# Reordering of the per-tile software pipeline on the scalar, vector and tensor engines in the attention and feed-forward loops

A Trainium2 kernel in raw Bass, reviewed for correctness before it was run.

## The reference

~~~python
import numpy as np
import jax
import jax.numpy as jnp
def _softmax(x, axis=-1):
    return jax.nn.softmax(x, axis=axis)
def _gelu(x):
    return jax.nn.gelu(x, approximate=True)
def _silu(x):
    return jax.nn.silu(x)
def _sigmoid(x):
    return jax.nn.sigmoid(x)
def _layernorm(x, axis=-1, eps=1e-05):
    m = jnp.mean(x, axis=axis, keepdims=True)
    v = jnp.var(x, axis=axis, keepdims=True)
    return (x - m) / jnp.sqrt(v + eps)
def _scatter_add(tgt, idx, src, axis=0):
    return tgt.at[idx].add(src)
def _segment_sum(src, seg, n):
    return jax.ops.segment_sum(src, seg, n)
kernel_name = 'mk_xattn_ffn_d1_seqx_r4_0668e9'
def setup_inputs(seed: int=0):
    np.random.seed(seed)
    _w = jnp.asarray
    def _rec_inputs():
        import jax
        import jax.numpy as jnp
        _rk = jax.random.key(seed)
        x = 7.22e-05 + 1 * jax.random.normal(jax.random.fold_in(_rk, 1), (2, 1024, 256), jnp.float32)
        _lenS = 1024 - jax.random.randint(jax.random.fold_in(_rk, 7), (2,), 0, max(1, 1024 // 4) + 1, jnp.int32)
        _lenS2 = 77 - jax.random.randint(jax.random.fold_in(_rk, 8), (2,), 0, max(1, 77 // 4) + 1, jnp.int32)
        _ctx_768P = jax.random.normal(jax.random.fold_in(_rk, 11), (2, 16, 192), jnp.float32)
        _ctx_768c = jax.random.dirichlet(jax.random.fold_in(_rk, 511), 0.3 * jnp.ones((16,), jnp.float32), (2, 77))
        _ctx_768t = jnp.einsum('bsk,bkd->bsd', _ctx_768c, _ctx_768P)
        _ctx_768t = _ctx_768t * jax.lax.rsqrt(jnp.mean(jnp.square(_ctx_768t)) + 1e-12) * 0.953939
        ctx_768 = -0.000191848 + 0.999787 * (_ctx_768t + 0.3 * jax.random.normal(jax.random.fold_in(_rk, 611), (2, 77, 192), jnp.float32))
        return (x, ctx_768)
    x, ctx_768 = _rec_inputs()
    def _L0_xattn_setup():
        import jax, jax.numpy as jnp
        import numpy as np
        HEADS = 8
        DIM_HEAD = 64
        SCALE = DIM_HEAD ** (-0.5)
        key = jax.random.key(seed)
        ks = jax.random.split(key, 7)
        B, Nq, Nc = (4, 512, 512)
        Dq, Dc = (256, 192)
        inner = HEADS * DIM_HEAD
        x = jax.random.normal(ks[0], (B, Nq, Dq), dtype=jnp.float32)
        context = jax.random.normal(ks[1], (B, Nc, Dc), dtype=jnp.float32)
        Wq = jax.random.normal(ks[2], (Dq, inner), dtype=jnp.float32) * Dq ** (-0.5)
        Wk = jax.random.normal(ks[3], (Dc, inner), dtype=jnp.float32) * Dc ** (-0.5)
        Wv = jax.random.normal(ks[4], (Dc, inner), dtype=jnp.float32) * Dc ** (-0.5)
        Wo = jax.random.normal(ks[5], (inner, Dq), dtype=jnp.float32) * inner ** (-0.5)
        bo = jax.random.normal(ks[6], (Dq,), dtype=jnp.float32) * 0.01
        return {'x': x, 'context': context, 'Wq': Wq, 'Wk': Wk, 'Wv': Wv, 'Wo': Wo, 'bo': bo}
    _L0_xattn_all = _L0_xattn_setup()
    _L0_xattn_in = {k: v for k, v in _L0_xattn_all.items() if k in ('Wq', 'Wk', 'Wv', 'Wo', 'bo')}
    del _L0_xattn_all
    def _L0_ffn_setup():
        import jax, jax.numpy as jnp
        import numpy as np
        EPS = 1e-05
        def act_quant(x):
            scale = 127.0 / jnp.clip(jnp.max(jnp.abs(x), axis=-1, keepdims=True), EPS, None)
            q = jnp.clip(jnp.round(x * scale), -128.0, 127.0) / scale
            return x + jax.lax.stop_gradient(q - x)
        def weight_quant(w):
            scale = 1.0 / jnp.clip(jnp.mean(jnp.abs(w)), EPS, None)
            q = jnp.clip(jnp.round(w * scale), -1.0, 1.0) / scale
            return w + jax.lax.stop_gradient(q - w)
        def bitlinear(x, w):
            return act_quant(x) @ weight_quant(w).T
        key = jax.random.key(seed)
        k1, k2, k3, k4 = jax.random.split(key, 4)
        H, I = (256, 1024)
        B, S = (4, 1024)
        init = 0.02
        x = jax.random.normal(k1, (B, S, H), dtype=jnp.float32)
        w_gate = jax.random.normal(k2, (I, H), dtype=jnp.float32) * init
        w_up = jax.random.normal(k3, (I, H), dtype=jnp.float32) * init
        w_down = jax.random.normal(k4, (H, I), dtype=jnp.float32) * init
        return {'x': x, 'w_gate': w_gate, 'w_up': w_up, 'w_down': w_down}
    _L0_ffn_all = _L0_ffn_setup()
    _L0_ffn_in = {k: v for k, v in _L0_ffn_all.items() if k in ('w_gate', 'w_up', 'w_down')}
    del _L0_ffn_all
    return {'x': x, 'ctx_768': ctx_768, 'L0_xattn_Wq': _L0_xattn_in['Wq'], 'L0_xattn_Wk': _L0_xattn_in['Wk'], 'L0_xattn_Wv': _L0_xattn_in['Wv'], 'L0_xattn_Wo': _L0_xattn_in['Wo'], 'L0_xattn_bo': _L0_xattn_in['bo'], 'L0_ffn_w_gate': _L0_ffn_in['w_gate'], 'L0_ffn_w_up': _L0_ffn_in['w_up'], 'L0_ffn_w_down': _L0_ffn_in['w_down']}
def reference(x, ctx_768, L0_xattn_Wq, L0_xattn_Wk, L0_xattn_Wv, L0_xattn_Wo, L0_xattn_bo, L0_ffn_w_gate, L0_ffn_w_up, L0_ffn_w_down):
    import jax
    import jax.numpy as jnp
    def _L0_xattn_ref(x, context, Wq, Wk, Wv, Wo, bo):
        import jax, jax.numpy as jnp
        import numpy as np
        HEADS = 8
        DIM_HEAD = 64
        SCALE = DIM_HEAD ** (-0.5)
        B, Nq, _ = x.shape
        q = (x @ Wq).reshape(B, Nq, HEADS, DIM_HEAD)
        k = (context @ Wk).reshape(B, context.shape[1], HEADS, DIM_HEAD)
        v = (context @ Wv).reshape(B, context.shape[1], HEADS, DIM_HEAD)
        sim = jnp.einsum('bihd,bjhd->bhij', q, k) * SCALE
        attn = jax.nn.softmax(sim, axis=-1)
        out = jnp.einsum('bhij,bjhd->bihd', attn, v)
        out = out.reshape(B, Nq, HEADS * DIM_HEAD)
        return out @ Wo + bo
    def _L0_ffn_ref(x, w_gate, w_up, w_down):
        import jax, jax.numpy as jnp
        import numpy as np
        EPS = 1e-05
        def act_quant(x):
            scale = 127.0 / jnp.clip(jnp.max(jnp.abs(x), axis=-1, keepdims=True), EPS, None)
            q = jnp.clip(jnp.round(x * scale), -128.0, 127.0) / scale
            return x + jax.lax.stop_gradient(q - x)
        def weight_quant(w):
            scale = 1.0 / jnp.clip(jnp.mean(jnp.abs(w)), EPS, None)
            q = jnp.clip(jnp.round(w * scale), -1.0, 1.0) / scale
            return w + jax.lax.stop_gradient(q - w)
        def bitlinear(x, w):
            return act_quant(x) @ weight_quant(w).T
        g = bitlinear(x, w_gate)
        u = bitlinear(x, w_up)
        h = jnp.square(jax.nn.relu(g)) * u
        return bitlinear(h, w_down)
    x = x + _L0_xattn_ref(_layernorm(x, axis=-1), ctx_768, L0_xattn_Wq, L0_xattn_Wk, L0_xattn_Wv, L0_xattn_Wo, L0_xattn_bo)
    x = x + _L0_ffn_ref(_layernorm(x, axis=-1), L0_ffn_w_gate, L0_ffn_w_up, L0_ffn_w_down)
    return x
_drawn_inputs = setup_inputs
def setup_inputs(seed=0):
    import zlib
    import numpy as np
    out = dict(_drawn_inputs(seed))
    spreads = {}
    factors = {'L0_xattn_bo': 6.197, 'L0_ffn_w_gate': 5.979, 'L0_ffn_w_up': 4.379, 'L0_ffn_w_down': 4.385}
    for name, (base, spread) in spreads.items():
        noise = np.random.default_rng([zlib.crc32(name.encode()), seed]).standard_normal(out[name].shape)
        drawn = base * np.exp(spread * noise) if base else spread * noise
        out[name] = jnp.asarray(drawn.astype(out[name].dtype))
    for name, factor in factors.items():
        out[name] = (out[name] * factor).astype(out[name].dtype)
    return out
~~~

## The kernel before

This version passed the check below.

Parts that the change does not touch are left out, as marked.

~~~python
from contextlib import ExitStack
import concourse.bass as bass
from concourse import mybir
F32 = mybir.dt.float32
F32R = mybir.dt.float32r
F16 = mybir.dt.float16
BF16 = mybir.dt.bfloat16
ALU = mybir.AluOpType
ACT = mybir.ActivationFunctionType
AX_X = mybir.AxisListType.X
P = 128
B, S, D = 2, 1024, 256
CTX, DC = 77, 192
H, DH = 8, 64
INNER = H * DH
FF = 1024
PER_BATCH = S // P
TILES = B * PER_BATCH
KD = D // P
KC = 2
PC = DC // KC
HC = INNER // P
ROWS = H * CTX
HALF = ROWS // 2
PT = 5
PAD = PT * P
KF = FF // P
HF = FF // 2
LN_EPS = 1e-5
Q_EPS = 1e-5
SCALE = DH ** -0.5
QMAX = 127.0
F16_ZERO = 1536.0
MAGIC = float(2 ** 23 + 0x6600)
ROUND = float(3 * 2 ** 22)
XG = 4
NG = TILES // XG
WCH = 6
WC = 1024
WARM_UP = 9
def build(nc, x, ctx_t, wq_t, wk, wv, wo, bo, wg_t, wu_t, wd_t, out):
    with ExitStack() as stack:
        def sb(name, shape, dt=F32):
            return stack.enter_context(nc.sbuf_tensor(name, shape, dt))
        def sem(name):
            return stack.enter_context(nc.semaphore(name))
# ... lines 47 to 110 left out
        bank = [stack.enter_context(nc.psum_tensor(f"bank{n}", [P, 512], F32)) for n in range(8)]
        xt_ps = bank[6][:, 0:KD * P].rearrange("p (k q) -> p k q", k=KD)
        pt_ps = (bank[4][:, 0:3 * P], bank[5][:, 0:2 * P])
        PT_CUT = (slice(0, 3), slice(3, PT))
# ... lines 115 to 129 left out
        xt_done, xt_hi_done, xt_lo_done = sem("xt_done"), sem("xt_hi_done"), sem("xt_lo_done")
        scores_done, max_done, exp_done = sem("scores_done"), sem("max_done"), sem("exp_done")
        inv_done, probs_done = sem("inv_done"), sem("probs_done")
        pt_done, pt_hi_done, pt_lo_done = sem("pt_done"), sem("pt_hi_done"), sem("pt_lo_done")
        attn_done, x1_done = sem("attn_done"), sem("x1_done")
# ... lines 135 to 148 left out
        IG = XG // B
# ... lines 150 to 153 left out
        AG = 4 * KD
        def v_place(c):
            return bank[4 + c // 2][:, (c % 2) * B * CTX:(c % 2 + 1) * B * CTX]
        BW_GROUPS = [(b, kt, min(2, PT - kt), bank[(7, 4, 5)[kt // 2]]) for b in range(B) for kt in range(0, PT, 2)]
        BG = len(BW_GROUPS) // B
        def after(t, n):
            return not isinstance(t, int) or t >= n
        def inside(t):
            return not isinstance(t, int) or 0 <= t < TILES
        @block.sync
        def _(sp):
# ... lines 165 to 184 left out
        def _(pool):
# ... lines 186 to 204 left out
            def normalise(t, u):
# ... lines 206 to 208 left out
                pool.tensor_tensor(probs[:, u, 0:ROWS].rearrange("p (h j) -> p h j", h=H),
                                   expd[:, u, :].rearrange("p (h j) -> p h j", h=H),
                                   inv_sum[:, u, :].unsqueeze(2).to_broadcast([P, H, CTX]),
                                   ALU.mult).then_inc(probs_done, 1)
            def centre(t, u):
                one = bass.ds(t, 1)
# ... lines 215 to 220 left out
                tiles = slice(half * PER_BATCH, (half + 1) * PER_BATCH)
                pool.wait_ge(ve2_done, (half + 1) * PER_BATCH)
                pool.tensor_tensor(rstd2[:, tiles], var_eps2[:, tiles], minus_half[:, tiles],
                                   ALU.pow).then_inc(rstd2_done, 1)
            for g in range(NG - 1):
                invert_std(g)
            normalise(0, 0)
            normalise(1, 1)
            invert_std(NG - 1)
            with pool.Fori(1, PER_BATCH - 1) as pair:
                t = 2 * pair
                for u in range(2):
                    normalise(t + u, u)
                    centre(t + u - 2, u)
            invert_std2(0)
            for t in range(TILES - 2, TILES + 2):
                if t < TILES:
                    normalise(t, t % 2)
                centre(t - 2, t % 2)
            invert_std2(1)
            def round_h(t, u):
                pool.wait_ge(hmul_done, t + 1)
                if after(t, 2):
                    pool.wait_ge(ht_done, t - 1)
                pool.sem_inc(pool_waited, 1)
                pool.tensor_scalar(h_rounded[:, u, :], h_sb[:, u, :], h_mul[:, u:u + 1], MAGIC, ALU.mult,
                                   ALU.add).then_inc(hr_done, 1)
            round_h(0, 0)
            round_h(1, 1)
            with pool.Fori(1, PER_BATCH) as pair:
                round_h(2 * pair, 0)
                round_h(2 * pair + 1, 1)
        @block.scalar
        def _(act):
            act.dma_start(ctx_sb[:, :, :], ctx_t.rearrange("(c p) n -> p c n", p=PC)).then_inc(kq_in, 16)
            act.dma_start(wv_sb[:, :, :], wv.rearrange("(c p) n -> p c n", p=PC)).then_inc(vo_in, 16)
            act.dma_start(wo_sb[:, :, :], wo.rearrange("(c p) n -> p c n", p=P)).then_inc(vo_in, 16)
            act.dma_start(bo_sb[:, :], bo.rearrange("(a n) -> a n", a=1)).then_inc(vo_in, 16)
            def split_xt(t, u):
                act.wait_ge(xt_done, t + 1)
                act.activation(xt_hi[:, u, :, :], xt_ps, ACT.Copy).then_inc(xt_hi_done, 1)
            def split_pt(t):
                for n in range(2):
                    act.wait_ge(pt_done, 2 * t + n + 1)
                    act.activation(pt_hi[:, PT_CUT[n], :], pt_ps[n].rearrange("p (k q) -> p k q", q=P),
                                   ACT.Copy).then_inc(pt_hi_done, 1)
            def exps(t, u):
                act.wait_ge(max_done, t + 1)
                if after(t, 2):
                    act.wait_ge(probs_done, t - 1)
                for h in range(H):
                    ps = bank[2 * u + h // (H // 2)]
                    col = (h % (H // 2)) * CTX
                    last = act.activation(expd[:, u, h * CTX:(h + 1) * CTX], ps[:, col:col + CTX], ACT.Exp,
                                          bias=neg_max[:, u, h:h + 1], accum_out=exp_sum[:, u, h:h + 1])
                last.then_inc(exp_done, 1)
            def split_bw(b):
                for n in range(b * BG, (b + 1) * BG):
                    _, kt, count, ps = BW_GROUPS[n]
                    act.wait_ge(bw_done, n + 1)
                    act.activation(bw_hi[:, b, kt:kt + count, :],
                                   ps[:, 0:count * D].rearrange("p (k d) -> p k d", k=count),
                                   ACT.Copy).then_inc(bw_hi_done, 1)
            def sum_w(n):
                act.wait_ge(w_in[n], 16)
                if n:
                    act.wait_ge(w_abs_done, n)
                act.activation(w_abs[:, :], w_sb[:, 2 * n:2 * n + 2, :].rearrange("p c n -> p (c n)"),
                               ACT.Abs, accum_out=w_sum[:, n:n + 1]).then_inc(w_abs_done, 1)
            def round_w(n):
                act.activation(w_sb[:, bass.ds(n, 1), :], w_sb[:, bass.ds(n, 1), :], ACT.Identity,
                               bias=w_tmp[:, 1:2], scale=w_scale[:, bass.ds(n, 1)]).then_inc(w_rounded, 1)
            def step(t, u):
                split_pt(t)
                if inside(t + 4):
                    split_xt(t + 4, u)
                if inside(t + 2):
                    exps(t + 2, u)
            act.wait_ge(k_done, 1)
            act.activation(kv_t[:, 0:3, :], bank[6][:, 0:3 * B * CTX].rearrange("p (c n) -> p c n", c=3),
                           ACT.Copy).then_inc(k_copied, 1)
            act.activation(kv_t[:, 3, :], bank[7][:, 0:B * CTX], ACT.Copy).then_inc(k_copied, 1)
            for g in range(AG):
                c, ps, heads = a_place(g)
                act.wait_ge(a_done, g + 1)
                act.activation(a_hi[:, :, c, :].rearrange("p b (h j) -> p h b j", h=H)[:, heads],
                               ps[:, 0:2 * B * CTX].rearrange("p (h b j) -> p h b j", h=2, b=B),
                               ACT.Copy, scale=SCALE).then_inc(a_hi_done, 1)
            split_xt(0, 0)
            act.wait_ge(v_done, 1)
            act.wait_ge(v_zeroed, 1)
            for c in range(2):
                for e in range(2):
                    col = (2 * CTX - P) * c + e * CTX
                    act.activation(v_diag[e * DH:(e + 1) * DH, :, c, col:col + CTX],
                                   v_place(c)[e * DH:(e + 1) * DH, :].rearrange("p (b j) -> p b j", b=B),
                                   ACT.Copy).then_inc(v_copied, 1)
            split_xt(1, 1)
            split_xt(2, 0)
            exps(0, 0)
            split_bw(0)
            sum_w(0)
            split_xt(3, 1)
            exps(1, 1)
            split_bw(1)
            sum_w(1)
            step(0, 0)
            sum_w(2)
            step(1, 1)
            act.wait_ge(w_scaled, 1)
            round_w(0)
            with act.Fori(1, PER_BATCH - 2) as pair:
                step(2 * pair, 0)
                step(2 * pair + 1, 1)
                round_w(pair)
            def gate_relu(t, f):
                act.wait_ge(gate_up_done, 2 * t + f + 1)
                if after(t, 1):
                    act.wait_ge(square_done, 2 * t + f - 1)
                act.activation(g_relu[:, f, :], bank[2 * f][:, :], ACT.Relu).then_inc(relu_done, 1)
            def gate_square(t, f):
                act.wait_ge(relu_done, 2 * t + f + 1)
                if after(t, 1):
                    act.wait_ge(h_done, 2 * t + f - 1)
                act.activation(g_sq[:, f, :], g_relu[:, f, :], ACT.Square).then_inc(square_done, 1)
            def copy_ht(t, u):
                act.wait_ge(ht_done, t + 1)
                if after(t, 2):
                    act.wait_ge(down_done, t - 1)
                act.activation(hq_t[:, u, :, :].rearrange("p k q -> p (k q)"), ht_ps[u], ACT.Copy,
                               bias=-F16_ZERO).then_inc(ht_copied, 1)
            def copy_xqt(t, u):
                act.wait_ge(xqt_done, t + 1)
                if after(t, 2):
                    act.wait_ge(gate_up_done, 2 * t - 2)
                act.activation(xq_t[:, u, :, :].rearrange("p k q -> p (k q)"), xq_ps, ACT.Copy,
                               bias=-F16_ZERO).then_inc(xqt_copied, 1)
            def ff_step(t, u):
                if inside(t + 2):
                    gate_relu(t + 2, 0)
                if inside(t):
                    copy_ht(t, u)
                if inside(t + 2):
                    gate_square(t + 2, 0)
                    gate_relu(t + 2, 1)
                if inside(t + 3):
                    copy_xqt(t + 3, 1 - u)
                if inside(t + 2):
                    gate_square(t + 2, 1)
            for t in range(TILES - 4, TILES):
                step(t, t % 2)
                if t == TILES - 2:
                    ff_step(-3, 1)
            for t in range(-2, 2):
                ff_step(t, t % 2)
            with act.Fori(1, PER_BATCH - 2) as pair:
                ff_step(2 * pair, 0)
                ff_step(2 * pair + 1, 1)
            for t in range(TILES - 4, TILES):
                ff_step(t, t % 2)
        @block.vector
        def _(dve):
            def ln_stats(g):
                dve.wait_ge(x_in[g], 16 * B)
                for t in range(g * XG, (g + 1) * XG):
                    dve.bn_stats(stats[:, t, :], x_sb[:, t, :]).then_inc(stats_done, 1)
                for t in range(g * XG, (g + 1) * XG):
                    dve.wait_ge(stats_done, t + 1)
                    dve.bn_aggr(mv[:, t, :], stats[:, t, :]).then_inc(mv_done, 1)
                dve.wait_ge(mv_done, (g + 1) * XG)
                dve.tensor_scalar(var_eps[:, g * XG:(g + 1) * XG], mv[:, g * XG:(g + 1) * XG, 1], LN_EPS, None,
                                  ALU.add).then_inc(ve_done, 1)
            def normalise_x(t, u):
                one = bass.ds(t, 1)
                if after(t, 2):
                    dve.wait_ge(xt_done, t - 1)
                dve.tensor_scalar(xn_sb[:, u, :].unsqueeze(1), x_sb[:, one, :],
                                  mv[:, one, 0:1].rearrange("p a b -> p (a b)"), rstd[:, one],
                                  ALU.subtract, ALU.mult).then_inc(xn_done, 1)
            def split_xt(t, u):
                dve.wait_ge(xt_hi_done, t + 1)
                dve.tensor_tensor(xt_lo[:, u, :, :], xt_ps, xt_hi[:, u, :, :].bitcast(F32),
                                  ALU.subtract).then_inc(xt_lo_done, 1)
            def score_max(t, u):
                dve.wait_ge(scores_done, t + 1)
                if after(t, 2):
                    dve.wait_ge(exp_done, t - 1)
                for n in range(2):
                    last = dve.tensor_reduce(neg_max[:, u, n * H // 2:(n + 1) * H // 2],
                                             bank[2 * u + n][:, 0:HALF].rearrange("p (h j) -> p h j", j=CTX),
                                             AX_X, ALU.max, negate=True)
                last.then_inc(max_done, 1)
            def invert(t, u):
                dve.wait_ge(exp_done, t + 1)
                dve.reciprocal(inv_sum[:, u, :], exp_sum[:, u, :]).then_inc(inv_done, 1)
            def split_pt(t):
                for n in range(2):
                    dve.wait_ge(pt_hi_done, 2 * t + n + 1)
                    dve.tensor_tensor(pt_lo[:, PT_CUT[n], :], pt_ps[n].rearrange("p (k q) -> p k q", q=P),
                                      pt_hi[:, PT_CUT[n], :].bitcast(F32), ALU.subtract).then_inc(pt_lo_done, 1)
            def split_bw(b):
                for n in range(b * BG, (b + 1) * BG):
                    _, kt, count, ps = BW_GROUPS[n]
                    dve.wait_ge(bw_hi_done, n + 1)
                    dve.tensor_tensor(bw_lo[:, b, kt:kt + count, :].rearrange("p k d -> p (k d)"), ps[:, 0:count * D],
                                      bw_hi[:, b, kt:kt + count, :].rearrange("p k d -> p (k d)").bitcast(F32),
                                      ALU.subtract).then_inc(bw_lo_done, 1)
            def residual(t, u):
                one = bass.ds(t, 1)
                dve.wait_ge(attn_done, t + 1)
                dve.tensor_tensor(x_sb[:, one, :], x_sb[:, one, :], bank[7][:, 0:D].unsqueeze(1),
                                  ALU.add).then_inc(x1_done, 1)
            def residual_stats(t, u):
                dve.wait_ge(x1_done, t + 1)
                dve.sem_inc(dve_waited, 1)
                dve.bn_stats(stats2[:, u, :].unsqueeze(1), x_sb[:, bass.ds(t, 1), :]).then_inc(stats2_done, 1)
            def aggregate(t, u):
                dve.wait_ge(stats2_done, t + 1)
                if after(t, 2):
                    dve.wait_ge(xc_done, t - 1)
                dve.sem_inc(dve_waited, 1)
                dve.bn_aggr(mv2[:, u, :], stats2[:, u, :]).then_inc(agg2_done, 1)
            def add_eps(t, u):
                dve.wait_ge(agg2_done, t + 1)
                dve.tensor_scalar(var_eps2[:, bass.ds(t, 1)], mv2[:, u, 1:2], LN_EPS, None,
                                  ALU.add).then_inc(ve2_done, 1)
            def magnitude(t):
                one = bass.ds(t, 1)
                dve.wait_ge(xc_done, t + 1)
                dve.tensor_reduce(x_amax[:, one], xc_sb[:, one, :], AX_X, ALU.max,
                                  apply_absolute_value=True).then_inc(xamax_done, 1)
            def clip_w(n):
                one = bass.ds(n, 1)
                dve.wait_ge(w_rounded, n + 1)
                dve.tensor_scalar(w_q[:, one, :], w_sb[:, one, :], ROUND, 1.0, ALU.subtract,
                                  ALU.min).then_inc(w_clipped, 1)
            def clip_w_below(n):
                one = bass.ds(n, 1)
                dve.wait_ge(w_clipped, n + 1)
                dve.tensor_scalar(w_q[:, one, :], w_q[:, one, :], -1.0, None, ALU.max).then_inc(w_quantised, 1)
            def step(t, u):
                if inside(t + 4):
                    normalise_x(t + 4, u)
                if inside(t + 1):
                    invert(t + 1, 1 - u)
                if inside(t):
                    split_pt(t)
                if after(t, 1):
                    residual(t - 1, 1 - u)
                if inside(t + 4):
                    split_xt(t + 4, u)
                if after(t, 1):
                    residual_stats(t - 1, 1 - u)
                if after(t, 2):
                    magnitude(t - 2)
                if after(t, 1):
                    aggregate(t - 1, 1 - u)
                if inside(t + 3):
                    score_max(t + 3, 1 - u)
                if after(t, 1):
                    add_eps(t - 1, 1 - u)
            def quantiser_x(half):
                tiles = slice(half * PER_BATCH, (half + 1) * PER_BATCH)
                base = 8 * half
                dve.wait_ge(xamax_done, (half + 1) * PER_BATCH)
                dve.wait_ge(rstd2_done, half + 1)
                dve.tensor_tensor(x_step[:, tiles], x_amax[:, tiles], rstd2[:, tiles], ALU.mult).then_inc(xcoef, 1)
                dve.wait_ge(xcoef, base + 1)
                dve.tensor_scalar(x_step[:, tiles], x_step[:, tiles], Q_EPS, None, ALU.max).then_inc(xcoef, 1)
                dve.wait_ge(xcoef, base + 2)
                dve.reciprocal(x_inv[:, tiles], x_step[:, tiles]).then_inc(xcoef, 1)
                dve.tensor_tensor(x_step2[:, tiles], x_step[:, tiles], x_step[:, tiles], ALU.mult).then_inc(xcoef, 1)
                dve.wait_ge(xcoef, base + 4)
                dve.scalar_tensor_tensor(x_mul[:, tiles], x_inv[:, tiles], QMAX, rstd2[:, tiles], ALU.mult,
                                         ALU.mult).then_inc(xcoef, 1)
                dve.scalar_tensor_tensor(h_unit[:, tiles], x_step2[:, tiles], w_gain[:, 0:1], x_step[:, tiles],
                                         ALU.mult, ALU.mult).then_inc(xcoef, 1)
                dve.wait_ge(xcoef, base + 6)
                dve.reciprocal(x_inv[:, tiles], h_unit[:, tiles]).then_inc(xcoef, 1)
                dve.tensor_scalar(h_unit_down[:, tiles], h_unit[:, tiles], w_mean[:, 2:3], None,
                                  ALU.mult).then_inc(xcoef, 1)
                dve.wait_ge(xcoef, base + 8)
                dve.tensor_scalar(h_least[:, tiles], x_inv[:, tiles], Q_EPS, None, ALU.mult).then_inc(least_done, 1)
                dve.wait_ge(least_done, half + 1)
            ln_stats(0)
            dve.wait_ge(rstd_done, 1)
            normalise_x(0, 0)
            for g in range(AG):
                c, ps, heads = a_place(g)
                hi, lo = (m[:, :, c, :].rearrange("p b (h j) -> p b h j", h=H)[:, :, heads] for m in (a_hi, a_lo))
                dve.wait_ge(a_hi_done, g + 1)
                for b in range(B):
                    last = dve.scalar_tensor_tensor(
                        lo[:, b], ps[:, 0:2 * B * CTX].rearrange("p (h b j) -> p b h j", h=2, b=B)[:, b],
                        SCALE, hi[:, b].bitcast(F32), ALU.mult, ALU.subtract)
                last.then_inc(a_lo_done, 1)
            split_xt(0, 0)
            dve.wait_ge(v_done, 1)
            dve.wait_ge(v_zeroed, 1)
            for c in range(2, HC):
                for e in range(2):
                    col = (2 * CTX - P) * c + e * CTX
                    dve.tensor_copy(v_diag[e * DH:(e + 1) * DH, :, c, col:col + CTX],
                                    v_place(c)[e * DH:(e + 1) * DH, :].rearrange("p (b j) -> p b j", b=B)
# ... lines 525 to 544 left out
                              ALU.mult).then_inc(w_consts, 1)
            dve.wait_ge(w_consts, 5)
            dve.tensor_scalar(w_gain[:, 0:1], w_tmp[:, 0:1], w_mean[:, 1:2], None, ALU.mult).then_inc(w_scaled, 1)
            dve.wait_ge(rstd_done, NG)
            with dve.Fori(1, PER_BATCH - 2) as pair:
                step(2 * pair, 0)
                clip_w(pair - 1)
                step(2 * pair + 1, 1)
                clip_w_below(pair - 1)
            def round_x(t, u):
                one = bass.ds(t, 1)
                if after(t, 2):
                    dve.wait_ge(xqt_done, t - 1)
                dve.tensor_scalar(x_rounded[:, u, :].unsqueeze(1), xc_sb[:, one, :], x_mul[:, one], MAGIC, ALU.mult,
                                  ALU.add).then_inc(xr_done, 1)
            def gated(t, u, f):
                dve.wait_ge(square_done, 2 * t + f + 1)
                if f == 0 and after(t, 2):
                    dve.wait_ge(hr_done, t - 1)
                dve.tensor_tensor(h_sb[:, u, f * HF:(f + 1) * HF], bank[2 * f + 1][:, :], g_sq[:, f, :],
                                  ALU.mult).then_inc(h_done, 1)
            def magnitude_h(t, u):
                dve.wait_ge(h_done, 2 * t + 2)
                dve.tensor_reduce(h_amax[:, u:u + 1], h_sb[:, u, :], AX_X, ALU.max,
                                  apply_absolute_value=True).then_inc(hamax_done, 1)
            def step_h(t, u):
                dve.wait_ge(hamax_done, t + 1)
                dve.tensor_scalar(h_step[:, u:u + 1], h_amax[:, u:u + 1], h_least[:, bass.ds(t, 1)], 1.0 / QMAX,
                                  ALU.max, ALU.mult).then_inc(hstep_done, 1)
            def invert_step_h(t, u):
                dve.wait_ge(hstep_done, t + 1)
                if after(t, 2):
                    dve.wait_ge(hr_done, t - 1)
                dve.reciprocal(h_mul[:, u:u + 1], h_step[:, u:u + 1]).then_inc(hmul_done, 1)
            def unit_y(t, u):
                dve.tensor_scalar(y_unit[:, bass.ds(t, 1)], h_step[:, u:u + 1], h_unit_down[:, bass.ds(t, 1)], None,
                                  ALU.mult).then_inc(yunit_done, 1)
            def finish(t, u):
                one = bass.ds(t, 1)
                dve.wait_ge(yunit_done, t + 1)
                dve.wait_ge(down_done, t + 1)
                dve.scalar_tensor_tensor(x_sb[:, one, :], bank[7][:, 0:D].unsqueeze(1), y_unit[:, one],
                                         x_sb[:, one, :], ALU.mult, ALU.add).then_inc(y_done, 1)
            def ff_step(t, u):
                if inside(t + 1) and after(t, -1):
                    gated(t + 1, 1 - u, 1)
                    magnitude_h(t + 1, 1 - u)
                if after(t, 2):
                    finish(t - 2, u)
                if inside(t + 1) and after(t, -1):
                    step_h(t + 1, 1 - u)
                if inside(t + 4):
                    round_x(t + 4, u)
                if inside(t + 1) and after(t, -1):
                    invert_step_h(t + 1, 1 - u)
                if inside(t + 2):
                    gated(t + 2, u, 0)
                if inside(t + 1) and after(t, -1):
                    unit_y(t + 1, 1 - u)
            for t in range(TILES - 4, TILES):
                step(t, t % 2)
                if t == TILES - 4:
                    clip_w(WCH - 1)
                    clip_w_below(WCH - 1)
                if t == TILES - 3:
                    quantiser_x(0)
                    round_x(0, 0)
                if t == TILES - 2:
                    ff_step(-3, 1)
            last_u = (TILES - 1) % 2
            residual(TILES - 1, last_u)
            residual_stats(TILES - 1, last_u)
            magnitude(TILES - 2)
            aggregate(TILES - 1, last_u)
            add_eps(TILES - 1, last_u)
            ff_step(-2, 0)
            magnitude(TILES - 1)
            quantiser_x(1)
            for t in range(-1, 2):
                ff_step(t, t % 2)
            with dve.Fori(1, PER_BATCH - 2) as pair:
                ff_step(2 * pair, 0)
                ff_step(2 * pair + 1, 1)
            for t in range(TILES - 4, TILES):
                ff_step(t, t % 2)
            for t in range(TILES - 2, TILES):
                finish(t, t % 2)
        @block.tensor
        def _(pe):
            W2 = B * CTX
            def project(w, places, done):
                for c in range(HC):
                    for k in range(KC):
                        last = pe.matmul(places[c], w[:, k, c * P:(c + 1) * P], ctx_sb[:, k, :],
                                         start=(k == 0), stop=(k == KC - 1))
                last.then_inc(done, 1)
            def project_values(b):
                for n in range(b * BG, (b + 1) * BG):
                    _, first, count, ps = BW_GROUPS[n]
                    if n >= BG:
                        pe.wait_ge(bw_lo_done, n - BG + 1)
                    for kt in range(first, first + count):
                        o = ps[:, (kt - first) * D:(kt - first + 1) * D]
                        chunks = [c for c in (kt - 1, kt) if 0 <= c < HC]
                        for c in chunks:
                            last = pe.matmul(o, v_diag[:, b, c, (kt - c) * P:(kt - c + 1) * P], wo_sb[:, c, :],
                                             start=(c == chunks[0]), stop=(c == chunks[-1] and kt < PT - 1))
                        if kt == PT - 1:
                            last = pe.matmul(o, bias_row[:, :], bo_sb[:, :], start=False, stop=True)
                    last.then_inc(bw_done, 1)
            def transpose_x(t, u):
                pe.wait_ge(xn_done, t + 1)
                if after(t, 1):
                    pe.wait_ge(xt_lo_done, t)
                for k in range(KD):
                    last = pe.transpose(xt_ps[:, k, :], xn_sb[:, u, k * P:(k + 1) * P], ident[:, :])
                last.then_inc(xt_done, 1)
            def scores(t, u):
                pe.wait_ge(xt_lo_done, t + 1)
                if after(t, 2):
                    pe.wait_ge(exp_done, t - 1)
                n = 0
                for left, rights in ((xt_hi, (a_hi, a_lo)), (xt_lo, (a_hi,))):
                    for k in range(KD):
                        for right in rights:
                            for s in range(2):
                                last = pe.matmul(bank[2 * u + s][:, 0:HALF], left[:, u, k, :],
                                                 right[:, u, k, s * HALF:(s + 1) * HALF],
                                                 start=(n == 0), stop=(n == 5))
                            n += 1
                last.then_inc(scores_done, 1)
            def transpose_p(t, u):
                pe.wait_ge(probs_done, t + 1)
                if after(t, 1):
                    pe.wait_ge(pt_lo_done, 2 * t)
                for n in range(2):
                    for k in range(PT_CUT[n].start, PT_CUT[n].stop):
                        q = (k - PT_CUT[n].start) * P
                        last = pe.transpose(pt_ps[n][:, q:q + P], probs[:, u, k * P:(k + 1) * P], ident[:, :])
                    last.then_inc(pt_done, 1)
            def attend(t, u):
                pe.wait_ge(pt_lo_done, 2 * t + 2)
                if after(t, 1):
                    pe.wait_ge(x1_done, t)
                n = 0
                for left, rights in ((pt_hi, (bw_hi, bw_lo)), (pt_lo, (bw_hi,))):
                    for k in range(PT):
                        for right in rights:
                            last = pe.matmul(bank[7][:, 0:D], left[:, k, :], right[:, u, k, :],
                                             start=(n == 0), stop=(n == 3 * PT - 1))
                            n += 1
                last.then_inc(attn_done, 1)
            def step(t, u):
                transpose_p(t, u)
                if inside(t + 4):
                    transpose_x(t + 4, u)
                if inside(t + 3):
                    scores(t + 3, 1 - u)
                attend(t, u)
            pe.wait_ge(ident_set, 4)
            for _ in range(WARM_UP):
                pe.matmul(bank[0][:, 0:P], ident[:, :], ident[:, :], start=True, stop=True)
            pe.wait_ge(kq_in, 48)
            project(wk_sb, [bank[6][:, c * W2:(c + 1) * W2] for c in range(3)] + [bank[7][:, 0:W2]], k_done)
            pe.wait_ge(k_copied, 2)
            for g in range(AG):
                c, ps, heads = a_place(g)
                for n, h in enumerate(range(heads.start, heads.stop, heads.step)):
                    rows = slice((h % 2) * DH, (h % 2 + 1) * DH)
                    last = pe.matmul(ps[:, n * W2:(n + 1) * W2], wq_sb[rows, h // 2, c * P:(c + 1) * P],
                                     kv_t[rows, h // 2, :], start=True, stop=True)
                last.then_inc(a_done, 1)
            pe.wait_ge(a_lo_done, 6)
            pe.wait_ge(vo_in, 48)
            project(wv_sb, [v_place(c) for c in range(HC)], v_done)
            pe.wait_ge(a_lo_done, AG)
            transpose_x(0, 0)
            transpose_x(1, 1)
            scores(0, 0)
            transpose_x(2, 0)
            scores(1, 1)
            pe.wait_ge(v_copied, 2 * HC)
            pe.wait_ge(consts_set, 6)
            project_values(0)
            transpose_x(3, 1)
            scores(2, 0)
            project_values(1)
            pe.wait_ge(bw_lo_done, 2 * BG)
            step(0, 0)
            step(1, 1)
            pe.wait_ge(w_abs_done, 3)
            pe.wait_ge(xt_lo_done, 6)
            pe.matmul(bank[6][:, 0:3], ones[:, :], w_sum[:, 0:3], start=True, stop=True).then_inc(w_sum_done, 1)
            pe.wait_ge(w_consts, 1)
            with pe.Fori(1, PER_BATCH - 2) as pair:
                step(2 * pair, 0)
                step(2 * pair + 1, 1)
            def transpose_xq(t, u):
                pe.wait_ge(xr_done, t + 1)
                if after(t, 1):
                    pe.wait_ge(xqt_copied, t)
                for k in range(KD):
                    half_words = x_rounded[:, u, k * P:(k + 1) * P].bitcast(F16)[:, 0:2 * P:2]
                    last = pe.transpose(xq_ps[:, k * P:(k + 1) * P], half_words, ident16[:, :])
                last.then_inc(xqt_done, 1)
            def gate_up(t, u, f):
                if f == 0:
# ... lines 752 to 754 left out
                for m in range(2):
                    for k in range(KD):
                        last = pe.matmul(bank[2 * f + m][:, :], xq_t[:, u, k, :],
                                         w_q[:, 2 * m + k, f * HF:(f + 1) * HF],
                                         start=(k == 0), stop=(k == KD - 1))
                last.then_inc(gate_up_done, 1)
            def transpose_h(t, u):
                pe.wait_ge(hr_done, t + 1)
                if after(t, 2):
                    pe.wait_ge(ht_copied, t - 1)
                for k in range(KF):
                    half_words = h_rounded[:, u, k * P:(k + 1) * P].bitcast(F16)[:, 0:2 * P:2]
                    last = pe.transpose(ht_ps[u][:, k * P:(k + 1) * P], half_words, ident16[:, :])
                last.then_inc(ht_done, 1)
            def down(t, u):
                pe.wait_ge(ht_copied, t + 1)
                if after(t, 1):
                    pe.wait_ge(y_done, t)
                for k in range(KF):
                    rhs = w_q[:, 4 + k // 4, (k % 4) * D:(k % 4 + 1) * D]
                    last = pe.matmul(bank[7][:, 0:D], hq_t[:, u, k, :], rhs, start=(k == 0), stop=(k == KF - 1))
                last.then_inc(down_done, 1)
            def ff_step(t, u):
                if inside(t + 2):
                    gate_up(t + 2, u, 0)
                if inside(t):
                    transpose_h(t, u)
                if inside(t + 2):
                    gate_up(t + 2, u, 1)
                if inside(t + 3):
                    transpose_xq(t + 3, 1 - u)
                if after(t, 1):
                    down(t - 1, 1 - u)
            for t in range(TILES - 4, TILES):
                step(t, t % 2)
                if t == TILES - 2:
                    pe.wait_ge(xt_lo_done, TILES)
                    ff_step(-3, 1)
            pe.wait_ge(exp_done, TILES)
            pe.wait_ge(w_quantised, WCH)
            ff_step(-2, 0)
# ... lines 796 to 806 left out
def kernel(x, ctx_768, L0_xattn_Wq, L0_xattn_Wk, L0_xattn_Wv, L0_xattn_Wo, L0_xattn_bo,
# ... lines 808 to 826 left out
    ins = [nc.dram_tensor(k, a.shape, F32, kind="ExternalInput").ap() for k, a in arrays.items()]
    out = nc.dram_tensor("out", (B, S, D), F32, kind="ExternalOutput").ap()
# ... lines 829 to 831 left out
~~~

## The change

The change shortens the critical path of the two steady-state loops without altering any arithmetic. In attention, the exponentials are split into two halves around the ScalarE copy of the transposed x. Scores are issued before the next transpose, and VectorE inverts the sums and adds the residual first. In the feed-forward loop the first square follows its ReLU directly, and the VectorE quantiser steps are regrouped.

~~~diff
--- before.py
+++ after.py
@@ -263,18 +263,20 @@
                 for n in range(2):
                     act.wait_ge(pt_done, 2 * t + n + 1)
                     act.activation(pt_hi[:, PT_CUT[n], :], pt_ps[n].rearrange("p (k q) -> p k q", q=P),
                                    ACT.Copy).then_inc(pt_hi_done, 1)
-            def exps(t, u):
-                act.wait_ge(max_done, t + 1)
-                if after(t, 2):
-                    act.wait_ge(probs_done, t - 1)
-                for h in range(H):
+            def exps(t, u, part):
+                if part == 0:
+                    act.wait_ge(max_done, t + 1)
+                    if after(t, 2):
+                        act.wait_ge(probs_done, t - 1)
+                for h in range(part * H // 2, (part + 1) * H // 2):
                     ps = bank[2 * u + h // (H // 2)]
                     col = (h % (H // 2)) * CTX
                     last = act.activation(expd[:, u, h * CTX:(h + 1) * CTX], ps[:, col:col + CTX], ACT.Exp,
                                           bias=neg_max[:, u, h:h + 1], accum_out=exp_sum[:, u, h:h + 1])
-                last.then_inc(exp_done, 1)
+                if part == 1:
+                    last.then_inc(exp_done, 1)
             def split_bw(b):
                 for n in range(b * BG, (b + 1) * BG):
                     _, kt, count, ps = BW_GROUPS[n]
                     act.wait_ge(bw_done, n + 1)
@@ -291,12 +293,14 @@
                 act.activation(w_sb[:, bass.ds(n, 1), :], w_sb[:, bass.ds(n, 1), :], ACT.Identity,
                                bias=w_tmp[:, 1:2], scale=w_scale[:, bass.ds(n, 1)]).then_inc(w_rounded, 1)
             def step(t, u):
                 split_pt(t)
+                if inside(t + 2):
+                    exps(t + 2, u, 0)
                 if inside(t + 4):
                     split_xt(t + 4, u)
                 if inside(t + 2):
-                    exps(t + 2, u)
+                    exps(t + 2, u, 1)
             act.wait_ge(k_done, 1)
             act.activation(kv_t[:, 0:3, :], bank[6][:, 0:3 * B * CTX].rearrange("p (c n) -> p c n", c=3),
                            ACT.Copy).then_inc(k_copied, 1)
             act.activation(kv_t[:, 3, :], bank[7][:, 0:B * CTX], ACT.Copy).then_inc(k_copied, 1)
@@ -316,13 +320,15 @@
                                    v_place(c)[e * DH:(e + 1) * DH, :].rearrange("p (b j) -> p b j", b=B),
                                    ACT.Copy).then_inc(v_copied, 1)
             split_xt(1, 1)
             split_xt(2, 0)
-            exps(0, 0)
+            exps(0, 0, 0)
+            exps(0, 0, 1)
             split_bw(0)
             sum_w(0)
             split_xt(3, 1)
-            exps(1, 1)
+            exps(1, 1, 0)
+            exps(1, 1, 1)
             split_bw(1)
             sum_w(1)
             step(0, 0)
             sum_w(2)
@@ -357,12 +363,12 @@
                                bias=-F16_ZERO).then_inc(xqt_copied, 1)
             def ff_step(t, u):
                 if inside(t + 2):
                     gate_relu(t + 2, 0)
+                    gate_square(t + 2, 0)
                 if inside(t):
                     copy_ht(t, u)
                 if inside(t + 2):
-                    gate_square(t + 2, 0)
                     gate_relu(t + 2, 1)
                 if inside(t + 3):
                     copy_xqt(t + 3, 1 - u)
                 if inside(t + 2):
@@ -458,25 +464,27 @@
                 one = bass.ds(n, 1)
                 dve.wait_ge(w_clipped, n + 1)
                 dve.tensor_scalar(w_q[:, one, :], w_q[:, one, :], -1.0, None, ALU.max).then_inc(w_quantised, 1)
             def step(t, u):
+                if inside(t + 1):
+                    invert(t + 1, 1 - u)
+                if after(t, 1):
+                    residual(t - 1, 1 - u)
                 if inside(t + 4):
                     normalise_x(t + 4, u)
-                if inside(t + 1):
-                    invert(t + 1, 1 - u)
                 if inside(t):
                     split_pt(t)
                 if after(t, 1):
-                    residual(t - 1, 1 - u)
+                    residual_stats(t - 1, 1 - u)
+                if after(t, 2):
+                    magnitude(t - 2)
+                if after(t, 1):
+                    aggregate(t - 1, 1 - u)
+                if inside(t) and inside(t + 3):
+                    score_max(t + 3, 1 - u)
                 if inside(t + 4):
                     split_xt(t + 4, u)
-                if after(t, 1):
-                    residual_stats(t - 1, 1 - u)
-                if after(t, 2):
-                    magnitude(t - 2)
-                if after(t, 1):
-                    aggregate(t - 1, 1 - u)
-                if inside(t + 3):
+                if not inside(t):
                     score_max(t + 3, 1 - u)
                 if after(t, 1):
                     add_eps(t - 1, 1 - u)
             def quantiser_x(half):
@@ -587,21 +595,20 @@
                                          x_sb[:, one, :], ALU.mult, ALU.add).then_inc(y_done, 1)
             def ff_step(t, u):
                 if inside(t + 1) and after(t, -1):
                     gated(t + 1, 1 - u, 1)
-                    magnitude_h(t + 1, 1 - u)
                 if after(t, 2):
                     finish(t - 2, u)
                 if inside(t + 1) and after(t, -1):
-                    step_h(t + 1, 1 - u)
+                    magnitude_h(t + 1, 1 - u)
                 if inside(t + 4):
                     round_x(t + 4, u)
                 if inside(t + 1) and after(t, -1):
+                    step_h(t + 1, 1 - u)
                     invert_step_h(t + 1, 1 - u)
+                    unit_y(t + 1, 1 - u)
                 if inside(t + 2):
                     gated(t + 2, u, 0)
-                if inside(t + 1) and after(t, -1):
-                    unit_y(t + 1, 1 - u)
             for t in range(TILES - 4, TILES):
                 step(t, t % 2)
                 if t == TILES - 4:
                     clip_w(WCH - 1)
@@ -695,12 +702,12 @@
                             n += 1
                 last.then_inc(attn_done, 1)
             def step(t, u):
                 transpose_p(t, u)
+                if inside(t + 3):
+                    scores(t + 3, 1 - u)
                 if inside(t + 4):
                     transpose_x(t + 4, u)
-                if inside(t + 3):
-                    scores(t + 3, 1 - u)
                 attend(t, u)
             pe.wait_ge(ident_set, 4)
             for _ in range(WARM_UP):
                 pe.matmul(bank[0][:, 0:P], ident[:, :], ident[:, :], start=True, stop=True)
~~~

## The check

The check is the build for the chip, then a run in the instruction-level simulator with its race detector on. The run must end, and the outputs must be finite and agree with the reference within bounds. The ways it can end:

A. it passes
B. a data race: two accesses to the same memory (SBUF, PSUM or DRAM) that nothing orders, a PSUM bank conflict among them
C. a semaphore race: a wait that different increments can meet, or an increment or clear that is not ordered with a wait and can change what the wait sees
D. deadlock or hang: instructions wait on each other for ever, whether the build finds the cycle, the simulator stops, or the run times out
E. NaN or inf turns up in an output or on the way
F. wrong values: finite, but they differ from the reference by more than the check allows
G. a read of memory that was never written or still holds another tile's data, or an access out of bounds
H. the build refuses the kernel: no space, an operand or instruction that the hardware rules do not allow, or a check of the builder such as low-precision accumulation
I. the chip stops the program with an error

## The review, before the run

Every instruction, operand and increment survives the edit; only the order within each engine's queue moves. The risks are a wait cycle, a guard that rested on the old order, or a miscount at the loop edges.

**Attention wait cycle, step t.**
- PE runs `transpose_p(t)`, `scores(t+3)`, `transpose_x(t+4)`, `attend(t)`. `scores(t+3)` needs `xt_lo_done >= t+4` (VectorE step t-1) and `exp_done >= t+2` (ScalarE step t-1). `transpose_x(t+4)` needs `xn_done >= t+5`, from `normalise_x(t+4)` in VectorE step t.
- ScalarE `exps(t+2,u,0)` needs `max_done >= t+3` (VectorE step t-1) and `probs_done >= t+1`. The latter is Pool's `normalise(t)`, fed by `invert(t)` in VectorE step t-1. `split_xt(t+4)` then needs only the PE transpose.
- VectorE `invert(t+1)` now leads and needs `exp_done >= t+2`, from ScalarE step t-1. `residual(t-1)` needs `attend(t-1)`, whose `pt_lo` came from VectorE step t-1. `score_max(t+3)` now precedes `split_xt(t+4)`, and PE now issues `scores(t+3)` before `transpose_x(t+4)`. No edge points forward.

**Edges.** `if not inside(t): score_max(t+3, 1-u)` has dropped the `inside(t+3)` test. It would add a stray `max_done` at t = -4. Tile 0 is handled by the explicit `normalise_x(0, 0)` and `split_xt(0, 0)`, so the elided prologue should start at -3, giving `score_max(0)`, `(1)`, `(2)`. For t = 14 and 15 both branches are false; t = 12 issues `score_max(15)`. That makes 16 increments. At t = -1, `invert(0)` needs `exps(0)`, which follows `split_xt(2, 0)` on ScalarE and needs nothing from VectorE step -1.

**Split exponentials.** `part * H // 2` gives heads 0–3 and 4–7, on banks `2u` and `2u+1`. `exp_done` rises once per tile, on head 7, in ScalarE order. Part 0 carries both waits and part 1 follows in the same queue. `scores(t+3)` and `score_max(t+3)` wait `exp_done >= t+2`, so neither the banks nor `neg_max` change early. `exp_sum` and `inv_sum` stay guarded through `probs_done` and `inv_done`.

**Buffers around the PE swap.** `xt_hi[u]` and `xt_lo[u]` for tile t+4 replace tile t+2. `transpose_x(t+4)` still follows `scores(t+2)` on PE, and matmuls complete in program order (the Trainium skill, "PSUM — Partial Sum Buffer"). Bank 6 is held by `xt_lo_done >= t+4`. The weight-sum matmul keeps its own `xt_lo_done, 6` wait, and the hand-over to the feed-forward loop keeps `xt_lo_done, TILES`. Bank 7 is held by `x1_done`, banks 4 and 5 by `pt_lo_done`.

**VectorE small buffers.** `residual_stats`, `aggregate` and `add_eps` keep their order and their waits on `x1_done`, `stats2_done` and `agg2_done`. `mv2` reuse keeps `xc_done`.

**Feed-forward loop.**
- `gate_square(t+2,0)` needs `relu_done 2t+5`, just issued, and `h_done 2t+3`, which is `gated(t+1,·,0)` in VectorE step t-1. It does not depend on `copy_ht(t)`, so moving ahead of it is safe.
- `gate_relu(t+2,1)` needs PE's second half, which should wait for `gated(t+1,·,1)`, first in VectorE step t. That needs only the square at the end of ScalarE step t-1.
- `finish(t-2)` needs `down(t-2)` in PE step t-1, which needs `copy_ht(t-2)` and `finish(t-3)`. Moving it before `magnitude_h` adds no cycle.
- `step_h` waits `hamax_done`; `invert_step_h` waits `hstep_done`, which also covers `unit_y` next in the queue. `h_mul` and `h_sb` reuse keep their `hr_done` waits.
- At t = -2 VectorE runs only `round_x(2,0)` and `gated(0,0,0)`; at t = -1 the `after(t, -1)` branches start, as before.

**Numerics and build.** No operand, dtype, shape or accumulation order changes. Loop variables make `inside` true, so `Fori` bodies emit each call once.

**Least trusted place.** The `not inside(t)` branch together with the elided VectorE prologue, followed by the elided waits in `gate_up`.

Chances: A 90%, B 3%, C 1%, D 4%, E 0.5%, F 0.5%, G 0.5%, H 0.4%, I 0.1%.

Forecast: A

## The result

The version passed the check.

## Why

The change moves instructions within engine queues. It alters no operand, and as far as the printed lines show each increment is issued as often as before. The places to look are therefore a wait cycle, a guard that depended on the old order, and a miscount at a loop edge.

**VectorE waits for scores before it splits the next x.** In step t, `score_max(t + 3, 1 - u)` now precedes `split_xt(t + 4, u)`. It needs `scores(t+3)`, which waits `xt_lo_done >= t+4`. That count is reached by `split_xt(t+3)` in VectorE step t-1. On PE, `scores(t+3)` now precedes `transpose_x(t+4)`, so it does not wait for `xn_done` at t+5. A slip would be to keep the old PE order and put `score_max(t+3)` ahead of `normalise_x(t+4)`. PE would then hold `transpose_x(t+4)` in front of `scores(t+3)`, while VectorE held `score_max(t+3)` in front of `normalise_x(t+4)`, and each would wait for the other (not run).

**`residual(t-1)` moves ahead of `split_pt(t)`.** `attend(t-1)` waits `pt_lo_done >= 2t`, which `split_pt(t-1)` in the previous VectorE step supplies. Had it been `residual(t)`, `attend(t)` would need a split queued behind it (not run).

**The exponentials in two parts.** `if part == 1:` keeps `exp_done` at one increment per tile, after head 7. The waits on `exp_done` in `scores`, `score_max` and `invert` keep their meaning. Incrementing on both parts would double the count and let those waits pass early (not run). `inv_sum` reuse rests on the same count: `invert(t+1)` waits `exp_done >= t+2`, and `exps(t+1, ·, 0)` waited `probs_done >= t`. That covers `normalise(t-1)`, the last reader of that half.

**Buffers for transposed x.** `xt_hi[u]` and `xt_lo[u]` of tile t+4 replace those of t+2. ScalarE writes after `xt_done >= t+5`, and on PE `transpose_x(t+4)` still follows `scores(t+2)`.

**Loop edges.** For a `Fori` variable `inside` is true, so `if inside(t) and inside(t + 3):` emits `score_max` and `if not inside(t):` does not. For t = 12 the first emits `score_max(15)`. For t = 13 to 15 neither does. Testing only `inside(t + 3)` in both places would emit it twice per step and put `max_done` ahead (not run).

**Feed-forward.** `gate_square(t+2, 0)` needs `relu_done` 2t+5, just issued, and `h_done` 2t+3, which is `gated(t+1, ·, 0)` from VectorE step t-1. `gated(t+1, ·, 1)` needs `square_done` 2t+4 from the end of ScalarE step t-1. `unit_y` has no wait of its own. It stays behind the `hstep_done` wait of `invert_step_h`; placed before that wait, it would read `h_step` without one.

**Not settled.** The VectorE prologue, the Pool waits inside `normalise` and `centre`, and the waits at the head of `gate_up` are left out above. The pass says that they hold in the simulator, but their reasoning cannot be quoted. No timing is shown, so whether the critical path became shorter is open.

## On a chip

The pass shows ordering and values in the simulator, not the speed-up, for which nothing is shown. On a chip, two engines in the same PSUM bank and quadrant at the same time raise an error rather than stall (the Trainium skill, "PSUM — Partial Sum Buffer"), so the semaphore guards on the banks must hold at real engine speeds too; in the printed code they are counted waits, which do not depend on timing.

## The review in hindsight

The forecast was right. What decided it was tracing most of the moved waits to a producer in an earlier step or earlier in the same one: `scores(t+3)` to `xt_lo_done` from VectorE step t-1, `invert(t+1)` to `exps` in ScalarE step t-1, and `residual(t-1)` to `attend(t-1)`. The count of `score_max` at t = 12, 14 and 15 covered the last edge (t = 13, which the review does not name, issues none either); the first edge rested on the left-out prologue.

Two places were thinner than the rest. `magnitude(t - 2)` also moved, ahead of `split_xt` (it already preceded `score_max`), and the review does not trace its wait on `xc_done`. `centre(t-2)` follows `normalise(t)` on Pool, and `normalise(t)` depends on `invert(t)` of VectorE step t-1, so no cycle arises as far as the printed lines show.

The line "`exp_sum` and `inv_sum` stay guarded through `probs_done` and `inv_done`" is loose for `inv_sum`. Its reuse is held by the `exp_done` wait in `invert`, through the `probs_done` wait in `exps`.

## What to carry to other kernels

When work is reordered within in-order engine queues, place each moved wait beside its producer and ask what stands in front of that producer in its own queue. A cycle may run through several queues, and one queue is enough when a wait stands ahead of its own producer. When a routine is split into parts on one in-order engine and its waits count whole routines, check that its completion increment still comes once, after the last part, and recheck buffers whose reuse is protected only through another semaphore. Where a call has moved under two complementary conditions, count how often it is emitted at both ends of the loop and inside dynamic loops.
